# A change to a kernel

A Trainium2 kernel in raw Bass. Each change is traced through the code before it is run; then its result is given, and at the end why.

## The inputs

From the reference program:

~~~python
kernel_name = 'mk_perceiver_d2_seqx_r4_9c1bb4'
~~~

The reference program's inputs, by name, type and shape:

~~~text
x: float32 [1, 256, 512]
ctx_2048: float32 [1, 4096, 512]
mask_BxS2_bk0: bool [1, 4096]
L0_attn_wq: float32 [512, 512]
L0_attn_wk: float32 [512, 512]
L0_attn_wv: float32 [512, 512]
L0_attn_wo: float32 [512, 512]
L0_ffn_gate_w: float32 [32, 512]
L0_ffn_w11: float32 [32, 256, 512]
L0_ffn_w33: float32 [32, 256, 512]
L0_ffn_w22: float32 [32, 512, 256]
L0_ffn_sw1: float32 [512, 512]
L0_ffn_sw2: float32 [512, 512]
L0_ffn_sw3: float32 [512, 512]
L1_attn_Wq: float32 [2048, 512]
L1_attn_bq: float32 [2048]
L1_attn_Wk: float32 [512, 512]
L1_attn_bk: float32 [512]
L1_attn_Wv: float32 [512, 512]
L1_attn_bv: float32 [512]
L1_attn_Wo: float32 [512, 2048]
L1_attn_bo: float32 [512]
L1_attn_key_weights: float32 [32]
L1_ffn_gate_w: float32 [512, 8]
L1_ffn_w_gate: float32 [8, 512, 352]
L1_ffn_w_up: float32 [8, 512, 352]
L1_ffn_w_down: float32 [8, 352, 512]
L1_ffn_sw_gate: float32 [512, 704]
L1_ffn_sw_up: float32 [512, 704]
L1_ffn_sw_down: float32 [704, 512]
~~~

## The kernel

This version passes the check below. Parts that the changes do not touch are left out, as marked.

~~~python
from contextlib import ExitStack
import concourse.bass as bass
from concourse import mybir
F32 = mybir.dt.float32
BF16 = mybir.dt.bfloat16
F32R = mybir.dt.float32r
ALU = mybir.AluOpType
ACT = mybir.ActivationFunctionType
AX = mybir.AxisListType
P = 128
T = 256
TA = T // P
D = 512
DC = D // P
S2 = 4096
EPS = 1e-5
HIGHEST = 3.4e38
SR = 6
WU = 2 * DC * P + D
XH = 16
XC = T // XH
XS = S2 * D // T
XT = XS // P
XHA = P // XC
XSCALE = 0.25
KR = 3 * XC + 2
# ... lines 27 to 41 stand in the diff
FIRST_BUSY = 18
class Count:
    def __init__(self, sem):
        self.sem, self.n = sem, 0
    def inc(self, ins, by=1):
        ins.then_inc(self.sem, by)
        self.n += by
        return self.n
def size(dt):
    return 2 if dt == BF16 else 1 if dt == mybir.dt.uint8 else 4
class Area:
    def __init__(self, nc, lo, hi):
        self.nc, self.base, self.hi = nc, lo, hi
    def at(self, kib, name, shape, dt=F32):
        n = size(dt)
        for d in shape[1:]:
            n *= d
        assert self.base + kib * 1024 + n <= self.hi, (name, kib, n)
        self.end = kib + n / 1024
        return self.nc.alloc_sbuf_tensor_at(name, shape, dt, offset=self.base + int(kib * 1024))
class Shared:
    pass
class Gates:
    pass
def setup(nc, ctx):
    g = Shared()
    g.nc = nc
    def sb(name, shape, dt=F32):
        return ctx.enter_context(nc.sbuf_tensor(name, shape, dt))
    def sem(name):
        return ctx.enter_context(nc.semaphore(name))
    g.sem = sem
    g.bank = ctx.enter_context(nc.psum_tensor("bank", [P, 8, 512], F32))
    g.ident = sb("ident", [P, P])
    g.identb = sb("identb", [P, P], BF16)
    g.X = sb("X", [P, TA, D])
    g.xn = sb("xn", [P, TA, D])
    g.xnT = sb("xnT", [P, DC, T])
    g.stats = sb("stats", [P, TA, 6])
    g.mv = sb("mv", [P, TA, 2])
    g.rstd = sb("rstd", [P, TA, 1])
    g.var = sb("var", [P, TA, 1])
    g.std = sb("std", [P, TA, 1])
    g.small = sb("head_sums", [P, 8, 2])
    g.rden = sb("head_rden", [P, 4, 2])
    g.warm = sb("warm", [P, 1])
    g.arena_size = 184 * 1024
    slab = ctx.enter_context(nc.sbuf_tensor("slab", [P, g.arena_size // 4], F32))
    g.slab = slab
    base = nc.sbuf_base - g.arena_size
    g.area = Area(nc, base, base + g.arena_size)
    g.ident_ready = sem("ident_ready")
    g.dve_step = Count(sem("dve_step"))
    g.var_ready = sem("var_ready")
    g.std_ready = sem("std_ready")
    g.xn_ready = sem("xn_ready")
    g.xn_turned = sem("xn_turned")
    g.xnT_ready = sem("xnT_ready")
    g.stage = 0
    return g
def norm_dve(g, dve, k, link):
    nc = g.nc
    for a in range(TA):
        ins = nc.vector.bn_stats(g.stats[:, a, :], g.X[:, a, :])
    link(ins)
    for a in range(TA):
        ins = nc.vector.bn_aggr(g.mv[:, a, :], g.stats[:, a, :])
    link(ins)
    nc.vector.tensor_scalar(g.var[:, :, :], g.mv[:, :, 1:2], EPS, None, ALU.add).then_inc(g.var_ready, 1)
    dve.wait_ge(g.std_ready, k + 1)
    link(nc.vector.reciprocal(g.rstd[:, :, :], g.std[:, :, :]))
    if k == 0:
        for a in range(TA):
            ins = nc.vector.tensor_scalar(g.std[:, a, :], g.rstd[:, a, :], g.rstd[:, a, :], None, ALU.mult)
        link(ins)
        for a in range(TA):
            ins = nc.vector.tensor_scalar(g.std[:, a, :], g.std[:, a, :], -0.5, g.var[:, a, :], ALU.mult, ALU.mult)
        link(ins)
        for a in range(TA):
            ins = nc.vector.tensor_scalar(g.rstd[:, a, :], g.std[:, a, :], 1.5, g.rstd[:, a, :], ALU.add, ALU.mult)
        link(ins)
    else:
        link(nc.vector.tensor_tensor(g.std[:, :, :], g.rstd[:, :, :], g.rstd[:, :, :], ALU.mult))
        link(nc.vector.scalar_tensor_tensor(out=g.std[:, :, :], in0=g.std[:, :, :], scalar=-0.5, in1=g.var[:, :, :],
                                            op0=ALU.mult, op1=ALU.mult))
        link(nc.vector.scalar_tensor_tensor(out=g.rstd[:, :, :], in0=g.std[:, :, :], scalar=1.5, in1=g.rstd[:, :, :],
                                            op0=ALU.add, op1=ALU.mult))
    for a in range(TA):
        nc.vector.tensor_scalar(g.xn[:, a, :], g.X[:, a, :], g.mv[:, a, 0:1], g.rstd[:, a, :],
                                ALU.subtract, ALU.mult).then_inc(g.xn_ready, 1)
def norm_act(g, act, k):
    act.wait_ge(g.ident_ready, 2)
    g.nc.scalar.activation(g.warm[:, :], g.ident[:, 0:1], ACT.Sqrt)
    act.wait_ge(g.var_ready, k + 1)
    g.nc.scalar.activation(g.std[:, :, :], g.var[:, :, :], ACT.Sqrt).then_inc(g.std_ready, 1)
def norm_turn_act(g, act, k):
    for a in range(TA):
        act.wait_ge(g.xn_turned, TA * (k - 1) + a + 1)
        g.nc.scalar.copy(g.xnT[:, :, a * P:a * P + P],
                         g.bank[:, 6 + a, :].rearrange("p (d t) -> p d t", d=DC)).then_inc(g.xnT_ready, 1)
def keep_busy(g, times, b):
    wide = g.identb[:, :].unsqueeze(1).to_broadcast([P, 4, P])
    for i in range(times):
        g.nc.tensor.matmul(g.bank[:, b, :], g.identb[:, :], wide, start=True, stop=True)
def norm_turn_pe(g, pe, k):
    keep_busy(g, 8, 5)
    for a in range(TA):
        pe.wait_ge(g.xn_ready, TA * k + a + 1)
        for d in range(DC):
            ins = g.nc.tensor.transpose(g.bank[:, 6 + a, d * P:d * P + P], g.xn[:, a, d * P:d * P + P], g.ident[:, :])
        ins.then_inc(g.xn_turned, 1)
    keep_busy(g, 5, 5)
def cross_attention_0(g, x, ctx_rows, ctx_vt, first_loads):
    nc, sem, bank, ident, X, xn = g.nc, g.sem, g.bank, g.ident, g.X, g.xn
    dve_step = g.dve_step
    at = g.area.at
    kst = at(32, "kst", [P, 2, XK], F32R)
    qst = at(64, "qst", [P, XH, D], F32R)
    probs = at(96, "probs", [P, PR, 512])
    vraw = at(120, "vraw", [P, 2, XT, XC])
    vext = at(128, "vext", [P, 2, XT, 2 * XC])
    kraw = at(144, "kraw", [P, 2, 1024])
    ksplit = at(152, "ksplit", [P, 2, 1024], F32R)
    qsplit = at(160, "qsplit", [P, 2, TA, D], F32R)
    nd = [at(32, "nd0", [P, 4, 2, D]), at(144, "nd1", [P, 4, 2, D])]
    osb = at(168, "osb", [P, 2, D])
    pm = at(172, "pm", [P, 2, 4, 8])
    negmax = at(172.25, "negmax", [P, 2, 4])
# ... lines 170 to 177 stand in the diff
    kraw_loaded = [sem("kraw_loaded0"), sem("kraw_loaded1")]
    vraw_loaded = [sem("vraw_loaded0"), sem("vraw_loaded1")]
    split_step = sem("split_step")
    split_stored = sem("split_stored")
    first_high_stored = sem("first_high_stored")
    stack_lo = [sem("stack_lo0"), sem("stack_lo1")]
    stack_hi = [sem("stack_hi0"), sem("stack_hi1")]
    const_set = sem("const_set")
    v_ready = sem("v_ready")
    qsplit_ready = sem("qsplit_ready")
    pre_scores = sem("pre_scores")
    pre_reduced = sem("pre_reduced")
    negmax_ready = sem("negmax_ready")
    nsplit_step = sem("nsplit_step")
    negmax_turned = sem("negmax_turned")
    negmax_stacked = sem("negmax_stacked")
    scores = sem("scores")
    probs_ready = sem("probs_ready")
    pv_done = sem("pv_done")
    o_copied = sem("o_copied")
    o_stored = [sem("o_stored0"), sem("o_stored1")]
    nd_loaded = [sem("nd_loaded0"), sem("nd_loaded1")]
# ... lines 200 to 211 stand in the diff
        @block.sync
        def _(sp):
            def load_raw(h):
                sp.dma_start(kraw[:, h % 2, :], ctx_rows[h]).then_inc(kraw_loaded[h % 2], 16)
            def load_v(h):
                sp.dma_start(vraw[:, h % 2], ctx_vt[h]).then_inc(vraw_loaded[h % 2], 16)
            def load_nd(h):
                r = XC * (h % XHA)
                sp.dma_start(nd[h // XHA][r:r + XC].rearrange("c g k t -> c (g k) t"),
                             oscratch[h].rearrange("(q c) t -> c q t", c=XC)).then_inc(nd_loaded[h // XHA], 16)
            def store_split(h):
                sp.wait_ge(split_step, 2 * h + 2)
                sp.dma_start(kscratch[h].rearrange("k p n -> p k n"), ksplit[:, :, :].bitcast(F32)).then_inc(split_stored, 16)
            def load_rows(h, half, rows):
                row, part = rows
                keys = kscratch[h, part].rearrange("(c s) n -> c (s n)", c=XC)
                for j in range(2):
                    lo = half * XK // 2
                    sp.dma_start(kst[64 * j + row:64 * j + row + XC, h % 2, lo:lo + XK // 2].bitcast(F32),
                                 keys[:, j * XK + lo:j * XK + lo + XK // 2]).then_inc([stack_lo, stack_hi][half][h % 2], 16)
            def load_stack(h, half):
                if half == 0:
                    sp.wait_ge(split_stored, 16 * h + 16)
                if h >= 2:
                    sp.wait_ge(scores, XT * (h - 2) + XT // 2 * (half + 1))
                for rows in K_ROWS:
                    load_rows(h, half, rows)
            def load_q(h):
                for row, part in Q_ROWS:
# ... lines 241 to 246 stand in the diff
            sp.wait_ge(split_step, 1)
            sp.dma_start(kscratch[0, 0], ksplit[:, 0, :].bitcast(F32)).then_inc(first_high_stored, 16)
            sp.wait_ge(split_step, 2)
            sp.dma_start(kscratch[0, 1], ksplit[:, 1, :].bitcast(F32)).then_inc(split_stored, 16)
            sp.wait_ge(first_high_stored, 16)
            load_rows(0, 0, K_ROWS[0])
            load_rows(0, 0, K_ROWS[2])
            sp.wait_ge(split_stored, 16)
            load_rows(0, 0, K_ROWS[1])
            sp.wait_ge(stack_lo[0], 192)
            load_stack(0, 1)
            sp.wait_ge(qsplit_ready, 4)
            for h in range(XH):
                if h < XH - 1:
# ... lines 261 to 275 stand in the diff
                if h < XH - 2:
                    sp.wait_ge(split_step, 2 * h + 2)
                    load_raw(h + 2)
                    sp.wait_ge(v_ready, h + 1)
                    load_v(h + 2)
                if 3 <= h < 7:
                    first_loads(sp, h - 3)
            sp.wait_ge(o_stored[0], 16 * XH // 2)
            sp.wait_ge(nd_set, 2)
            load_nd(XH - 2)
            sp.wait_ge(scores, XT * (XH - 1))
            for h in range(XHA):
                load_nd(h)
        @block.gpsimd
        def _(pool):
            for j in range(2):
                nc.gpsimd.memset(qst[64 * j + 32:64 * j + 34, 0, :].bitcast(F32), 0.0).then_inc(const_set, 1)
            pool.wait_ge(const_set, 2)
            nc.gpsimd.memset(ident[:, :], 0.0).then_inc(g.ident_ready, 1)
            pool.wait_ge(g.ident_ready, 1)
            nc.gpsimd.affine_select(out=ident[:, :], in_=ident[:, :], compare_op=ALU.not_equal, fill=1.0, base=0,
                                    pattern=[[-1, P]], channel_multiplier=1).then_inc(g.ident_ready, 1)
            pool.wait_ge(g.ident_ready, 2)
            for j in range(2):
                nc.gpsimd.memset(kst[64 * j + 32:64 * j + 34, 0, 0:XK // 2].bitcast(F32), 1.0).then_inc(const_set, 1)
            pool.wait_ge(const_set, 4)
            def split(h):
                pool.wait_ge(kraw_loaded[h % 2], h // 2 * 16 + 16)
                if h > 0:
                    pool.wait_ge(split_stored, 16 * h)
                    if h == 1:
                        pool.wait_ge(first_high_stored, 16)
                    nc.gpsimd.tensor_copy(ksplit[:, 0, :], kraw[:, h % 2, :]).then_inc(split_step, 1)
                pool.wait_ge(split_step, 2 * h + 1)
                nc.gpsimd.tensor_tensor(ksplit[:, 1, :], kraw[:, h % 2, :], ksplit[:, 0, :].bitcast(F32),
                                        ALU.subtract).then_inc(split_step, 1)
            def values(h):
                pool.wait_ge(vraw_loaded[h % 2], h // 2 * 16 + 16)
                if h >= 2:
                    pool.wait_ge(pv_done, XG * (h - 1))
                nc.gpsimd.tensor_copy(vext[:, h % 2, :, 0:XC], vraw[:, h % 2]).then_inc(v_ready, 1)
            split(0)
            pool.wait_ge(qsplit_ready, 4)
            pool.wait_ge(split_step, 2)
            for j in range(2):
                nc.gpsimd.memset(kst[64 * j + 32:64 * j + 34, 0, XK // 2:XK].bitcast(F32), 1.0).then_inc(const_set, 1)
            pool.wait_ge(const_set, 6)
            split(1)
            pool.wait_ge(split_step, 4)
            for j in range(2):
                nc.gpsimd.memset(kst[64 * j + 32:64 * j + 34, 1, :].bitcast(F32), 1.0).then_inc(const_set, 1)
# ... lines 327 to 336 stand in the diff
            values(0)
# ... lines 338 to 349 stand in the diff
                if h < XH - 2:
                    split(h + 2)
        @block.vector
        def _(dve):
            def link(ins):
                dve.wait_ge(dve_step.sem, dve_step.inc(ins))
            dve.wait_ge(x_loaded, 16)
            norm_dve(g, dve, 0, link)
            for a in range(TA):
                dve.wait_ge(g.xn_ready, a + 1)
# ... lines 360 to 378 stand in the diff
            rows = ident[:, :].rearrange("p (e c) -> p c e", e=4)
            nc.vector.memset(select[:, 0, 0:XC], 0.0)
            nc.vector.tensor_reduce(select[:, 0, XC:], rows[:, 0:XC, :], AX.X, ALU.add)
            for n in range(2):
                ins = nc.vector.tensor_reduce(select[:, 1, n * XC:n * XC + XC], rows[:, XC:, :], AX.X, ALU.add)
            ins.then_inc(nd_set, 1)
            for a in (1, 0):
                dve.wait_ge(nd_loaded[a], 16 * (XHA - a))
                for q in range(1, 4):
                    link(nc.vector.tensor_tensor(nd[a][:, 0], nd[a][:, 0], nd[a][:, q], ALU.add))
                link(nc.vector.reciprocal(nd[a][:, 1, 1, :], nd[a][:, 0, 1, :]))
                link(nc.vector.tensor_tensor(nd[a][:, 0, 0, :], nd[a][:, 0, 0, :], nd[a][:, 1, 1, :], ALU.mult))
                link(nc.vector.tensor_tensor(X[:, a, :], X[:, a, :], nd[a][:, 0, 0, :], ALU.add))
            dve.wait_ge(last_summed, 1)
            link(nc.vector.reciprocal(last_rden[96:P, :], bank[96:P, 0, :]))
            dve.wait_ge(last_summed, 2)
            link(nc.vector.tensor_tensor(last_num[96:P, :], bank[96:P, 1, :], last_rden[96:P, :], ALU.mult))
            nc.vector.tensor_tensor(X[96:P, 1, :], X[96:P, 1, :], last_num[96:P, :], ALU.add).then_inc(x_final, 1)
            dve.wait_ge(x_final, 1)
        @block.scalar
        def _(act):
            def copy_o(h):
                act.wait_ge(pv_done, XG * (h + 1))
# ... lines 402 to 410 stand in the diff
            nc.scalar.copy(ksplit[:, 0, :], kraw[:, 0, :]).then_inc(split_step, 1)
            act.wait_ge(g.var_ready, 1)
            nc.scalar.activation(g.std[:, :, :], g.var[:, :, :], ACT.Sqrt).then_inc(g.std_ready, 1)
            for row, part in Q_ROWS:
                act.wait_ge(qsplit_ready, part + 1)
# ... lines 416 to 426 stand in the diff
                    nc.scalar.activation(probs[:, (XT * h + n) % PR, :], bank[:, bank_of(h, n), :], ACT.Exp,
                                         scale=XSCALE).then_inc(probs_ready, 1)
                    if n == 4 and h > 0:
                        copy_o(h - 1)
# ... lines 431 to 444 stand in the diff
                    if r == 0:
                        pe.wait_ge(stack_lo[h % 2], 192 * (h // 2 + 1))
                        pe.wait_ge(const_set, 4 if h == 0 else 10)
                    if r == 16:
                        pe.wait_ge(stack_hi[h % 2], 96 * (h // 2 + 1))
                        pe.wait_ge(const_set, 6)
                    if h > 0 or r >= 2:
                        pe.wait_ge(pre_reduced, XP * h + r - 1)
                ins = nc.tensor.matmul(bank[:, 2 * (r % 2) + j, :], qst[64 * j:64 * j + KR, h, tt * P:tt * P + P],
                                       kst[64 * j:64 * j + KR, h % 2, c * 512:c * 512 + 512], start=True, stop=True)
# ... lines 455 to 470 stand in the diff
                cols = slice(D // 2 * half, D // 2 * half + D // 2)
                if half == 0:
                    pe.wait_ge(probs_ready, XT * h + 4 * q + 4)
                    if q == 0:
                        pe.wait_ge(v_ready, h + 1)
                        if h > 0:
                            pe.wait_ge(o_copied, h)
                for e in range(4):
                    n = 4 * q + e
                    ins = nc.tensor.matmul(bank[32 * e:32 * e + 32, 6, cols], vext[:, h % 2, chunk(n), :], probs[:, (XT * h + n) % PR, cols],
                                           start=q == 0 and half == 0, stop=q == XG - 1 and half == 1)
                if half == 1:
                    ins.then_inc(pv_done, 1)
            def pv_group(h, q):
                pe.wait_ge(probs_ready, XT * h + 4 * q + 4)
                if q == 0:
                    pe.wait_ge(v_ready, h + 1)
                    pe.wait_ge(o_copied, h)
                for e in range(4):
                    n = 4 * q + e
                    ins = nc.tensor.matmul(bank[32 * e:32 * e + 32, 6, :], vext[:, h % 2, chunk(n), :], probs[:, (XT * h + n) % PR, :],
                                           start=q == 0, stop=q == XG - 1)
                ins.then_inc(pv_done, 1)
            def late_score(h, n):
                s = n - 2 * LAGP
                if s >= 0:
                    score(h, s)
                elif h > 0:
                    score(h - 1, XT + s)
            def late_values(h, i):
                q, half = divmod(i - LAGP - 1 - PVLAG, 2)
                if q >= 0:
                    pv(h, q, half)
                elif h > 0:
                    pv(h - 1, XG + q, half)
            def keep_busy(times):
                for i in range(times):
                    for j in range(2):
                        nc.tensor.matmul(bank[:, 2 + j, :], qst[64 * j:64 * j + KR, XH - 2, 0:P],
                                         kst[64 * j:64 * j + KR, (XH - 1) % 2, 0:512], start=True, stop=True)
# ... lines 511 to 517 stand in the diff
                    pre(0, r, j)
# ... lines 519 to 543 stand in the diff
                    keep_busy(1)
                late_values(last, i)
            for q in range(XG + VLAG):
                if q < XG:
                    for e in range(4):
                        score(last, 4 * q + e)
                    keep_busy(2 - q % 2)
                if q == 0:
                    late_values(last, LAGP)
                elif q == 1:
                    late_values(last, LAGP + 1)
                    late_values(last, LAGP + 2)
                if q >= VLAG:
                    pv_group(last, q - VLAG)
            pe.wait_ge(nd_set, 3)
            pe.wait_ge(o_copied, XH)
            for n in (1, 0):
                nc.tensor.matmul(bank[96:P, 1 - n, :], select[:, n, :], osb[:, 1, :], start=True, stop=True).then_inc(last_summed, 1)
def self_attention(g, k, name, heads, dk, q_tiles, kv_tile_of, v_col_of, pairs, w, wo_high, wo_rest, table, kw, bias, area_at,
                   turned_sb, late, job_banks, turn_banks, fills, wo_slot, wo_early, w_loaded, tables_loaded, wo_loaded, first_loads, later_loads, ahead):
    nc, sem, bank, X = g.nc, g.sem, g.bank, g.X
    per = P // dk
    NQ = q_tiles * P
    NP = heads // 2
    jobs = [("k", 0, a) for a in range(TA)] + [("v", 0, a) for a in range(TA)]
    jobs += [("q", c, a) for c in range(NQ // 512) for a in range(TA)]
    J = len(jobs)
    EARLY = J - late
    at = lambda kib, what, shape: area_at(kib, f"{name}_{what}", shape)
    qtok = at(0, "qtok", [P, TA, NQ])
    kib = TA * NQ * 4 / 1024
    ktok = at(kib, "ktok", [P, TA, 512])
    vtok = at(kib + 4, "vtok", [P, TA, 512])
    rot = at(kib + 8, "rot", [P, 3, 2, 512])
    qT = at(kib + 20, "qT", [P, q_tiles, T])
    kT = at(2 * kib + 20, "kT", [P, 4, T])
    soft = at(2 * kib + 24, "soft", [P, SR, 3 * P])
    aohi = area_at(0, f"{name}_aohi", [P, q_tiles, T], F32R)
    aolo = area_at(kib + 20, f"{name}_aolo", [P, q_tiles, T], F32R)
    nmax = g.small[:, 0:4]
    denom = g.small[:, 4:8]
    rden = g.rden
    proj_done = sem(name + "_proj_done")
    rot_step = Count(sem(name + "_rot_step"))
    rotated = sem(name + "_rotated")
    v_copied = sem(name + "_v_copied")
    turned = sem(name + "_turned")
    turn_copied = sem(name + "_turn_copied")
    s_ready = sem(name + "_s_ready")
    maxed = sem(name + "_maxed")
    exp_done = sem(name + "_exp_done")
    inverted = sem(name + "_inverted")
    normed = sem(name + "_normed")
    p_turned = sem(name + "_p_turned")
    pt_copied = sem(name + "_pt_copied")
    pv_done = sem(name + "_pv_done")
    ao_hi = sem(name + "_ao_hi")
    ao_lo = sem(name + "_ao_lo")
    wo_hi = sem(name + "_wo_hi")
    wo_lo = sem(name + "_wo_lo")
    out_done = sem(name + "_out_done")
    rot_jobs = [j for j, (kind, c, a) in enumerate(jobs) if kind != "v"]
    v_jobs = [j for j, (kind, c, a) in enumerate(jobs) if kind == "v"]
    RJ = len(rot_jobs)
    RE = RJ - late - (1 if late else 0)
    TE = RE - (1 if late else 0)
    first_ahead, pieces = ahead[4:]
    def ends_tile(m):
        return 0 <= m < NP and (2 * m + 2) % per == 0
    def wo_tile_at(i):
        return i * q_tiles // NP if i < NP and i * q_tiles % NP == 0 else None
    with nc.Block() as block:
        @block.sync
        def _(sp):
            first_loads(sp)
            if later_loads:
                sp.wait_ge(proj_done, J)
                later_loads(sp)
        @block.tensor
        def _(pe):
# ... lines 624 to 642 left out
            def turn(r):
                kind, c, a = jobs[rot_jobs[r]]
                pe.wait_ge(rotated, r + 1)
                if r >= 2:
                    pe.wait_ge(turn_copied, r - 1)
                src = (ktok if kind == "k" else qtok)[:, a, 512 * c:512 * c + 512]
                for f in range(4):
                    ins = nc.tensor.transpose(bank[:, turn_banks[r], f * P:f * P + P], src[:, f * P:f * P + P], g.ident[:, :])
                ins.then_inc(turned, 1)
# ... lines 652 to 664 left out
            def turn_probs(n, fill):
# ... lines 666 to 669 left out
                for f in range(3):
                    ins = nc.tensor.transpose(bank[:, 2 + n % 2, f * P:f * P + P], soft[:, n % SR, f * P:f * P + P], g.ident[:, :])
# ... lines 672 to 700 left out
            for j in range(EARLY):
                may_project(j)
                project(j, range(DC))
                while r < RJ and rot_jobs[r] <= j - 2:
                    turn(r)
                    r += 1
            if not late:
                for r in range(r, RJ):
                    turn(r)
                    keep_busy(g, 6, 7)
            pe.wait_ge(v_copied, TA)
            for i in range(NP + 5):
                if late and 0 <= i - 1 < RJ - TE:
                    turn(TE + i - 1)
# ... lines 715 to 719 left out
                elif i < 3:
# ... lines 721 to 732 left out
        def _(dve):
            def link(ins):
                dve.wait_ge(g.dve_step.sem, g.dve_step.inc(ins))
            norm_dve(g, dve, k, link)
            def rotate(r):
# ... lines 738 to 741 left out
                if bias is not None:
                    row = bias[kind][:, 512 * c:512 * c + 512]
                    dve.wait_ge(rot_step.sem, rot_step.inc(nc.vector.tensor_tensor(rot[:, 2, r % 2, :], src, row, ALU.add)))
                    src = rot[:, 2, r % 2, :]
                tab = table[kind]
                cos = tab[:, a, 0, :].unsqueeze(1).to_broadcast([P, 512 // dk, dk])
# ... lines 748 to 754 left out
                for t in range(2):
                    s1 = sin[:, :, t].unsqueeze(1).to_broadcast([P, 512 // dk, dk // 2])
# ... lines 757 to 759 left out
                if kind == "q" and kw is not None:
                    n = rot_step.inc(nc.vector.tensor_tensor(rot[:, 0, r % 2, :], rot[:, 0, r % 2, :], rot[:, 1, r % 2, :], ALU.add))
                    dve.wait_ge(rot_step.sem, n)
                    f = kw[:, 512 // dk * c:512 // dk * (c + 1)].unsqueeze(2).to_broadcast([P, 512 // dk, dk])
# ... lines 764 to 834 left out
        def _(act):
            norm_act(g, act, k)
            norm_turn_act(g, act, k)
            def copy_turn(r):
# ... lines 839 to 841 left out
                nc.scalar.copy(dst[:, 4 * c:4 * c + 4, a * P:a * P + P],
# ... lines 843 to 850 left out
            def copy_turned(n):
# ... lines 852 to 854 left out
                nc.scalar.copy(turned_sb[n % 4][:, :], bank[:, 2 + n % 2, 0:3 * P]).then_inc(pt_copied, 1)
            def high_ao(m):
                q = 2 * m // per
                act.wait_ge(pv_done, 2 * m + 2)
                nc.scalar.copy(aohi[:, q, :], bank[:, 4 + q % 2, 0:T]).then_inc(ao_hi, 1)
            def high_ahead(piece):
# ... lines 861 to 864 left out
                ins = nc.scalar.copy(rings.hi[k][j][:, cols], raw[k][:, j, cols])
                if half == 1:
                    ins.then_inc(rings.w_hi, 1)
            def high_wo(q):
# ... lines 869 to 873 left out
                nc.scalar.copy(wo_high[:, wo_slot(q), :], w["o"][:, q, :]).then_inc(wo_hi, 1)
# ... lines 875 to 906 left out
def experts(g, k, name, E, width, choose, gate_w, gate_loaded, raw, raw_loaded, wall, cb, parts_at, rings, AHEAD, DONE,
            first_loads, later_loads, out=None):
    nc, sem, bank, X = g.nc, g.sem, g.bank, g.X
# ... lines 910 to 912 left out
    at = lambda kib, what, shape, dt=F32: g.area.at(kib, f"{name}_{what}", shape, dt)
# ... lines 914 to 970 left out
    def place(s, j):
        return (U * s + j) % 4
# ... lines 973 to 977 left out
    def cut_high(act, n, s, j):
# ... lines 979 to 982 left out
        nc.scalar.copy(hi[s % R][j][:, :], raw[s % 2][:, j, :]).then_inc(w_hi, 1)
# ... lines 984 to 987 left out
    with nc.Block() as block:
# ... lines 989 to 1013 left out
        def _(pe):
# ... lines 1015 to 1024 left out
            def down(n, s, j, last=False):
                u, r = n * U + j, rows[j]
                b = place(s, j)
                dn = 2 * DC * P
                pe.wait_ge(act_ready, u + 1)
                for a in range(TA):
                    for p, (l, w) in enumerate(((ahi, hi[s % R][j]), (alo, hi[s % R][j]), (ahi, lo[s % R][j]))):
                        ins = nc.tensor.matmul(bank[:, 4 + a, :], l[0:r, b, a * P:a * P + P], w[0:r, dn:dn + D],
                                               start=isinstance(n, int) and n == 0 and j == 0 and p == 0, stop=last and p == 2,
                                               skip_group_check=True)
                ins.then_inc(down_done, 1)
            def step(n, s, j):
                b, u, r = place(s, j), n * U + j, rows[j]
# ... lines 1038 to 1047 left out
                if isinstance(n, int) and u == AHEAD - 2:
                    pe.wait_ge(c_ready, 1)
                    for a in range(TA):
                        ins = nc.tensor.transpose(bank[0:E, 7, a * P:a * P + P], gates.c[:, a, :], g.ident[:, :])
# ... lines 1052 to 1054 left out
                elif not (isinstance(n, int) and n == 0):
# ... lines 1056 to 1058 left out
            down(N - 1, (N - 1) % 4, U - 1, last=True)
        @block.scalar
        def _(act):
# ... lines 1062 to 1068 left out
            nc.scalar.copy(xhi[:, :, :], g.xnT[:, :, :]).then_inc(x_hi, 1)
# ... lines 1070 to 1078 left out
            def step(n, s, j):
                b, u, r = place(s, j), n * U + j, rows[j]
# ... lines 1081 to 1087 left out
                nc.scalar.copy(ahi[0:r, b, :], acts[0:r, b % 2, :]).then_inc(act_hi, 1)
# ... lines 1089 to 1092 left out
        def _(dve):
            def link(ins):
                dve.wait_ge(g.dve_step.sem, g.dve_step.inc(ins))
# ... lines 1096 to 1103 left out
            def gate():
                dve.wait_ge(z_ready, 1)
                if choose == "softmax":
                    link(nc.vector.tensor_copy(G.z[:, :, :], bank[:, 6, 0:TA * E].rearrange("p (a e) -> p a e", a=TA)))
                    link(nc.vector.tensor_reduce(G.one[:, :, :], G.z[:, :, :], AX.X, ALU.max))
                    nc.vector.tensor_tensor(G.t[:, :, :], G.z[:, :, :], G.one[:, :, :].to_broadcast([P, TA, E]),
# ... lines 1110 to 1113 left out
                    link(nc.vector.tensor_tensor(G.s[:, :, :], G.s[:, :, :], G.one[:, :, :].to_broadcast([P, TA, E]), ALU.mult))
# ... lines 1115 to 1119 left out
                def keep_top(out, val, n, top):
# ... lines 1121 to 1123 left out
                    least = G.m8[:, :, top - 1:top].to_broadcast([P, TA, n])
# ... lines 1125 to 1129 left out
                    link(nc.vector.tensor_tensor(pre, pre, G.one[:, :, :].to_broadcast([P, TA, n]), ALU.add))
# ... lines 1131 to 1136 left out
                else:
# ... lines 1138 to 1141 left out
                    for op, row in ((ALU.mult, G.m), (ALU.add, G.g8)):
                        for a in range(TA):
                            link(nc.vector.tensor_tensor(z4[:, a], z4[:, a], row[:, a, :].unsqueeze(2).to_broadcast([P, 8, 4]), op))
# ... lines 1145 to 1148 left out
                    link(nc.vector.tensor_tensor(G.c[:, :, :], G.c[:, :, :], G.one[:, :, :].to_broadcast([P, TA, E]), ALU.mult))
# ... lines 1150 to 1153 left out
            def step(n, s, j):
                b, u, r = place(s, j), n * U + j, rows[j]
# ... lines 1156 to 1180 left out
def cross_attention_1(g, k, ctxT, ctxT_loaded, ctx_chunks, mask, first_loads, later_loads):
    nc, sem, bank, X = g.nc, g.sem, g.bank, g.X
    at = g.area.at
# ... lines 1184 to 1224 left out
    with nc.Block() as block:
# ... lines 1226 to 1237 left out
        def _(pe):
# ... lines 1239 to 1251 left out
            def turn(i):
                pe.wait_ge(exp_done, TA * (i * MP // MI) + TA)
                if i >= 2:
                    pe.wait_ge(p_lo, i - 1)
                for t in range(2):
                    for a in range(TA):
                        ins = nc.tensor.transpose(bank[:, 4 + i % 2, t * T + a * P:t * T + a * P + P],
                                                  pr[:, a, (2 * i + t) * P:(2 * i + t + 1) * P], g.ident[:, :])
                ins.then_inc(p_turned, 1)
# ... lines 1261 to 1273 left out
            for i in range(MI + 1):
                if i < MI:
                    turn(i)
# ... lines 1277 to 1279 left out
        def _(dve):
            def link(ins):
                dve.wait_ge(g.dve_step.sem, g.dve_step.inc(ins))
# ... lines 1283 to 1311 left out
            for i in range(MI):
# ... lines 1313 to 1317 left out
                elif i % 2 and 3 <= i < MI - 1:
# ... lines 1319 to 1327 left out
        def _(act):
            def cut_high(c):
# ... lines 1330 to 1333 left out
                elif c >= MC + 2:
                    act.wait_ge(pv_done, 2 * (c - MC - 1))
                nc.scalar.copy(whi[c % 2][:, :, :], x[:, :, :]).then_inc(w_hi, 1)
# ... lines 1337 to 1343 left out
            for a in range(TA):
                act.wait_ge(g.xn_turned, TA * (k - 1) + a + 1)
                nc.scalar.copy(xhi[:, :, a * P:a * P + P],
# ... lines 1347 to 1351 left out
            for i in range(MI):
# ... lines 1353 to 1355 left out
                nc.scalar.copy(phi[:, i % 4].rearrange("p t n -> p (t n)"), bank[:, 4 + i % 2, :]).then_inc(p_hi, 1)
# ... lines 1357 to 1359 left out
                elif i % 2:
# ... lines 1361 to 1372 left out
        sem, at = g.sem, g.area.at
# ... lines 1374 to 1454 left out
def kernel(**inputs):
# ... lines 1456 to 1494 left out
    arrays = {
        "x": v["x"].reshape(T, D),
        "ctx_rows": ctx.reshape(XH, P, 1024),
        "ctx_vt": c(ctx.reshape(XH, XC, XT, P).transpose(0, 3, 2, 1)),
# ... lines 1499 to 1522 left out
    ins = {n: nc.dram_tensor(n, a.shape, mybir.dt.from_np(a.dtype), kind="ExternalInput").ap() for n, a in arrays.items()}
# ... lines 1524 to 1527 left out
~~~

## The check

Each version is built for the chip and then run in the instruction-level simulator with its race detector on. The run must end, and the outputs must be finite and agree with the reference within bounds. A version can fail by a data race, a semaphore race, a deadlock, NaN or inf, wrong values, a read of memory that it has not written, or a refusal by the build. The simulator fills memory that was never written with NaN and refuses most reads of bytes that still belong to an earlier tile.

## Change 1, to the kernel above

~~~diff
--- before.py
+++ after.py
@@ -27,15 +27,12 @@
 XK = XS // 2
 XP = XT // 2
 XG = XT // 4
-XSLOTS = XT + 1
 PR = 12
 K_ROWS = [(0, 0), (XC, 1), (2 * XC + 2, 0)]
 Q_ROWS = [(0, 0), (XC, 0), (2 * XC + 2, 1)]
-NSW = 98
 LAGP = 7
 PVLAG = 2
-TURN_UNIT = 4
-TURN_AT = 2 * (XP + TURN_UNIT - LAGP)
+FIRST_V = LAGP + 1 + PVLAG
 S_BANKS = [4, 5, 7]
 LAST_BANKS = [0, 1, 4, 5, 7]
 VLAG = 2
@@ -170,8 +167,8 @@
     select = at(174.625, "select", [P, 2, 2 * XC])
     last_num = at(176, "last_num", [P, D])
     last_rden = at(178, "last_rden", [P, D])
-    identr = at(172.5, "identr", [P, P], F32R)
-    nsplit = at(173, "nsplit", [P, 4, NSW], F32R)
+    nsplit = at(172.5, "nsplit", [P, 2, 32], F32R)
+    nturned = at(172.75, "nturned", [P, 2, 32], F32R)
     kscratch = nc.dram_tensor("kscratch", [XH, 2, P, 1024], F32, kind="Internal").ap()
     oscratch = nc.dram_tensor("oscratch", [XH, P, D], F32, kind="Internal").ap()
     x_loaded = sem("x_loaded")
@@ -200,12 +197,10 @@
     nd_set = sem("nd_set")
     last_summed = sem("last_summed")
     x_final = sem("x_final")
-    def place(n):
-        return n if n < TURN_AT else n + 1
-    def s_bank(h, slot):
-        return S_BANKS[(XSLOTS * h + slot) % 3]
+    def s_bank(h, n):
+        return S_BANKS[(XT * h + n) % 3]
     def bank_of(h, n):
-        return LAST_BANKS[n % len(LAST_BANKS)] if h == XH - 1 else s_bank(h, place(n))
+        return LAST_BANKS[n % len(LAST_BANKS)] if h == XH - 1 else s_bank(h, n)
     def chunk(n):
         return n % 2 * (XT // 2) + n // 2
     with nc.Block() as block:
@@ -241,6 +236,13 @@
                     for j in range(2):
                         sp.dma_start(qst[64 * j + row:64 * j + row + XC, h, :].bitcast(F32),
                                      qsplit[XC * (h % XHA):XC * (h % XHA) + XC, part, h // XHA, :].bitcast(F32)).then_inc(stack_lo[h % 2], 16)
+            def stack_negmax(h):
+                sp.wait_ge(negmax_turned, h + 1)
+                blocks = nturned[:, h % 2, :].bitcast(F32).rearrange("(q r) c -> r q c", q=4)
+                for j in range(2):
+                    row = 64 * j + 32
+                    sp.dma_start(qst[row:row + 2, h, :].bitcast(F32).rearrange("w (t q c) -> w t q c", t=4, q=4),
+                                 blocks[0:8].rearrange("(w t) q c -> w t q c", w=2)).then_inc(negmax_stacked, 16)
             sp.dma_start(X[:, :, :], x.rearrange("(a p) d -> p a d", p=P)).then_inc(x_loaded, 16)
             load_raw(0)
             load_raw(1)
@@ -261,15 +263,19 @@
                     store_split(h + 1)
                     load_stack(h + 1, 0)
                     load_q(h + 1)
+                    if h > 0:
+                        stack_negmax(h)
                     load_stack(h + 1, 1)
                 if h == 0:
                     load_v(0)
                     load_v(1)
+                    stack_negmax(0)
                 if h == XH - 1:
                     sp.wait_ge(o_stored[0], 16 * (XH // 2 - 1))
                     sp.wait_ge(o_stored[1], 16 * (XH // 2 - 1))
                     for n in range(XHA, XH - 2):
                         load_nd(n)
+                    stack_negmax(h)
                 if h > 0:
                     sp.wait_ge(o_copied, h)
                     sp.dma_start(oscratch[h - 1], osb[:, (h - 1) % 2, :]).then_inc(o_stored[(h - 1) % 2], 16)
@@ -327,10 +333,8 @@
             for j in range(2):
                 nc.gpsimd.memset(qst[64 * j + 32:64 * j + 34, 1:XH, :].bitcast(F32), 0.0).then_inc(const_set, 1)
             pool.wait_ge(const_set, 10)
-            nc.gpsimd.tensor_copy(identr[:, :], ident[:, :]).then_inc(g.ident_ready, 1)
+            nc.gpsimd.tensor_copy(g.identb[:, :], ident[:, :]).then_inc(g.ident_ready, 1)
             pool.wait_ge(g.ident_ready, 3)
-            nc.gpsimd.tensor_copy(g.identb[:, :], ident[:, :]).then_inc(g.ident_ready, 1)
-            pool.wait_ge(g.ident_ready, 4)
             nc.gpsimd.memset(nsplit[:, :, :].bitcast(F32), 0.0).then_inc(const_set, 1)
             nc.gpsimd.memset(vext[:, :, :, XC:], 1.0).then_inc(const_set, 1)
             pool.wait_ge(const_set, 12)
@@ -338,12 +342,11 @@
             pool.wait_ge(v_ready, 1)
             for h in range(XH):
                 pool.wait_ge(negmax_ready, h + 1)
-                if h > 0:
-                    pool.wait_ge(negmax_turned, h)
-                both = negmax[:, h % 2, :].unsqueeze(2).to_broadcast([P, 4, 2])
-                nc.gpsimd.tensor_copy(nsplit[:, :, 32:97:64], both).then_inc(nsplit_step, 1)
+                if h >= 2:
+                    pool.wait_ge(negmax_turned, h - 1)
+                nc.gpsimd.tensor_copy(nsplit[:, h % 2, 0:4], negmax[:, h % 2, :]).then_inc(nsplit_step, 1)
                 pool.wait_ge(nsplit_step, 2 * h + 1)
-                nc.gpsimd.tensor_tensor(nsplit[:, :, 33:98:64], both, nsplit[:, :, 32:97:64].bitcast(F32),
+                nc.gpsimd.tensor_tensor(nsplit[:, h % 2, 4:8], negmax[:, h % 2, :], nsplit[:, h % 2, 0:4].bitcast(F32),
                                         ALU.subtract).then_inc(nsplit_step, 1)
                 if h < XH - 1:
                     values(h + 1)
@@ -360,19 +363,21 @@
                 nc.vector.tensor_copy(qsplit[:, 0, a], xn[:, a, :]).then_inc(qsplit_ready, 1)
                 dve.wait_ge(qsplit_ready, 2 * a + 1)
                 nc.vector.tensor_tensor(qsplit[:, 1, a], xn[:, a, :], qsplit[:, 0, a].bitcast(F32), ALU.subtract).then_inc(qsplit_ready, 1)
-            def stack_negmax(h):
-                dve.wait_ge(negmax_turned, h + 1)
-                nc.vector.tensor_copy(qst[96:98, h, :], bank[96:98, s_bank(h - 1, TURN_AT), :]).then_inc(negmax_stacked, 1)
+            def turn_negmax(h):
+                dve.wait_ge(nsplit_step, 2 * h + 2)
+                if h >= 2:
+                    dve.wait_ge(negmax_stacked, 32 * (h - 1))
+                nc.vector.transpose(nturned[:, h % 2, :], nsplit[:, h % 2, :]).then_inc(negmax_turned, 1)
             for h in range(XH):
                 for r in range(XP):
-                    if h >= 1 and r == TURN_UNIT:
-                        stack_negmax(h - 1)
+                    if h >= 1 and r == 1:
+                        turn_negmax(h - 1)
                     dve.wait_ge(pre_scores, XP * h + r + 1)
                     nc.vector.tensor_reduce(pm[:, h % 2, r % 4, r // 4:r // 4 + 1], bank[:, 2 * (r % 2):2 * (r % 2) + 2, :],
                                             AX.XY, ALU.max).then_inc(pre_reduced, 1)
                 dve.wait_ge(pre_reduced, XP * (h + 1))
                 nc.vector.tensor_reduce(negmax[:, h % 2, :], pm[:, h % 2], AX.X, ALU.max, negate=True).then_inc(negmax_ready, 1)
-            stack_negmax(XH - 1)
+            turn_negmax(XH - 1)
             dve.wait_ge(split_stored, 16 * XH)
             nc.vector.memset(nd[1][96:P, :, 0, :], 0.0).then_inc(nd_set, 1)
             nc.vector.memset(nd[1][96:P, :, 1, :], 1.0).then_inc(nd_set, 1)
@@ -402,9 +407,6 @@
                 if h >= 2:
                     act.wait_ge(o_stored[h % 2], h // 2 * 16)
                 nc.scalar.copy(osb[:, h % 2, :], bank[:, 6, :]).then_inc(o_copied, 1)
-            def stack_negmax(h):
-                act.wait_ge(negmax_turned, h + 1)
-                nc.scalar.copy(qst[32:34, h, :], bank[32:34, s_bank(h - 1, TURN_AT), :]).then_inc(negmax_stacked, 1)
             act.wait_ge(g.ident_ready, 2)
             nc.scalar.activation(g.warm[:, :], ident[:, 0:1], ACT.Sqrt)
             act.wait_ge(kraw_loaded[0], 16)
@@ -416,11 +418,8 @@
                 for j in range(2):
                     nc.scalar.dma_start(qst[64 * j + row:64 * j + row + XC, 0, :].bitcast(F32),
                                         qsplit[0:XC, part, 0, :].bitcast(F32)).then_inc(stack_lo[0], 16)
-            stack_negmax(0)
             for h in range(XH):
                 for n in range(XT):
-                    if n == TURN_AT and h < XH - 1:
-                        stack_negmax(h + 1)
                     act.wait_ge(scores, XT * h + n + 1)
                     if n % 4 == 0 and not (h == 0 and n < PR):
                         act.wait_ge(pv_done, XG * h + n // 4 + 1 - PR // 4)
@@ -431,14 +430,6 @@
             copy_o(XH - 1)
         @block.tensor
         def _(pe):
-            def turn(h):
-                pe.wait_ge(nsplit_step, 2 * h + 2)
-                if h > 0:
-                    pe.wait_ge(probs_ready, XT * (h - 1) + TURN_AT - 2)
-                for tt in range(4):
-                    ins = nc.tensor.matmul(bank[0:NSW, s_bank(h - 1, TURN_AT), tt * P:tt * P + P], nsplit[:, tt, :], identr[:, :],
-                                           start=True, stop=True)
-                ins.then_inc(negmax_turned, 1)
             def pre(h, r, j):
                 c, tt = r // 4, r % 4
                 if j == 1:
@@ -455,16 +446,14 @@
                 if j == 0:
                     ins.then_inc(pre_scores, 1)
             def score(h, n):
-                m, j, slot = n // 2, n % 2, place(n)
+                m, j = n // 2, n % 2
                 if n == 0:
-                    pe.wait_ge(negmax_stacked, 2 * h + 2)
+                    pe.wait_ge(negmax_stacked, 32 * (h + 1))
                 if h == XH - 1:
                     if n >= 2:
                         pe.wait_ge(probs_ready, XT * h + n + 1 - len(LAST_BANKS))
-                elif slot == TURN_AT + 3:
-                    pe.wait_ge(negmax_stacked, 2 * h + 4)
-                elif h > 0 or slot >= 3:
-                    pe.wait_ge(probs_ready, XT * h + (slot if slot < TURN_AT + 3 else slot - 1) - 2)
+                elif h > 0 or n >= 3:
+                    pe.wait_ge(probs_ready, XT * h + n - 2)
                 nc.tensor.matmul(bank[:, bank_of(h, n), :], kst[64 * j:64 * j + KR, h % 2, m * P:m * P + P],
                                  qst[64 * j:64 * j + KR, h, :], start=True, stop=True).then_inc(scores, 1)
             def pv(h, q, half):
@@ -511,7 +500,7 @@
             def first_busy(times, h):
                 for i in range(times):
                     for j in range(2):
-                        nc.tensor.matmul(bank[:, 4 + j, :], qst[64 * j:64 * j + KR, h, 0:P], kst[64 * j:64 * j + KR, h, 0:512],
+                        nc.tensor.matmul(bank[:, 4 + j, :], kst[64 * j:64 * j + KR, h, 0:P], kst[64 * j:64 * j + KR, h, 0:512],
                                          start=True, stop=True)
             for r in range(XP):
                 for j in (1, 0):
@@ -519,25 +508,23 @@
                 if r >= FIRST_BUSY:
                     first_busy(3, 0)
             pe.wait_ge(const_set, 12)
-            pe.wait_ge(g.ident_ready, 3)
             for h in range(XH - 1):
                 for i in range(XP):
-                    if i == TURN_UNIT:
-                        turn(h)
                     for e in range(2):
                         late_score(h, 2 * i + e)
                         pre(h + 1, i, 1 - e)
+                        if e == 0 and i == FIRST_V + 1:
+                            late_values(h, FIRST_V)
                     if h == 0 and i < LAGP:
                         first_busy(3, 1)
                     elif h == 0 and i < LAGP + 1 + PVLAG:
                         for n in range(2):
                             nc.tensor.matmul(bank[:, 6, :], qst[0:KR, 1, 0:P], kst[0:KR, 1, 0:512], start=True, stop=True)
-                    late_values(h, i)
+                    if i != FIRST_V:
+                        late_values(h, i)
             last = XH - 1
             pe.wait_ge(pre_reduced, XP * XH)
             for i in range(LAGP):
-                if i == TURN_UNIT:
-                    turn(last)
                 for e in range(2):
                     late_score(last, 2 * i + e)
                 if i % 2 == 0:
~~~

### Trace

1. Hunks in order.
 - Constants: `XSLOTS`, `NSW`, `TURN_UNIT`, `TURN_AT` go; `FIRST_V = LAGP + 1 + PVLAG` = 10.
 - Buffers: `identr` goes; `nsplit` becomes [P,2,32] at 172.5; `nturned` [P,2,32] is new at 172.75.
 - `s_bank` counts 64 scores a head, and `place` goes.
 - SP: new `stack_negmax`, two DMAs from `nturned` to `qst` rows 32:34 and 96:98, placed in the head loop.
 - Pool: `ident_ready` ends at 3; `nsplit` halves go to columns 0:4 and 4:8 of buffer h%2.
 - DVE: `turn_negmax`, a 32x32 transpose at r == 1, replaces the PSUM copy.
 - ACT: its `stack_negmax` and two calls go.
 - PE: `turn` goes; score waits change; `first_busy` uses `kst` as weights; the first value step moves to i == 11.

2. Space. XC=16, XS=8192, XT=64, XP=32, XG=16. `nsplit` is 2·32·4 = 256 bytes, 172.5 to 172.75; `nturned` ends at 173. `pm` ends at 172.25 and `negmax` takes 32 bytes after it; `select` starts at 174.625. No overlap among these buffers.

3. Is the new layout the same as the old one? Pool writes high parts in columns 0:4 (tt) and low parts in 4:8. The DVE transpose works on 32x32 blocks, so `nturned[32q+r, c] = nsplit[32q+c, r]`. Source partition is 32q+4w+t; destination is row w, column 128t+32q+c. Query index in `pre` is `tt*P` + partition, which is 128t+32q+c. High lands in row 32 and low in row 33, facing the ones in `kst`; j=1 serves 96:98. The logical mapping is right.

4. Are all transposed bytes written? `memset(nsplit[:, :, :].bitcast(F32), 0.0)` covers both buffers, and `pool.wait_ge(const_set, 12)` precedes the first copy: 10 plus the two memsets. Both operands of the transpose are SBUF, 4-byte, same start quadrant. The Trainium skill describes this transpose as 32x32 blocks in SBUF with both dimensions multiples of 32, which 128 by 32 satisfies.

5. Is the DMA source legal? `blocks[0:8].rearrange("(w t) q c -> w t q c", w=2)` steps 4 partitions in dim 0, one in t and 32 in q. The Trainium skill's DMA page says that an SBUF-side pattern whose non-leading dim steps whole partitions builds and runs, but on silicon takes the partition from dim 0 only. Read that way, t=1 would start 256 bytes later in the row, at the end of `nturned`, and q=1 8 KiB later. The flat reading of the access pattern reaches the intended partitions. The skill does not say which reading the simulator takes. On the chip this is a real defect; in this check it is an open risk, with E, F or G as the consequence. It is not a build refusal by the skill's account.

6. Score banks. `(64h+n)%3` is continuous over heads, so score n reuses the bank of n-3. `probs_ready, XT*h + n - 2` means exp n-3 has completed. At h=0, n<3 needs no wait: banks 4 and 5 held only `first_busy` output, and nothing printed in this block uses bank 7 earlier. Last head: n=2 takes bank 4 and waits for 958, exp of head 14, n=61; (896+61)%3=0 is bank 4. n=3 waits 959 for n=62 (957+1=958, 958%3=1, bank 5). n=4 waits 960 for n=63, bank 7. Exact. n=0,1 use banks 0,1, behind `pre_reduced, XP * XH`.

7. Buffer reuse. Pool rewrites `nsplit` buffer h%2 after `negmax_turned, h - 1`, so head h-2's transpose has finished. DVE rewrites `nturned` after `negmax_stacked, 32 * (h - 1)`, so both DMAs of heads 0..h-2 must be in. `negmax` buffer h-1 is rewritten at the end of DVE head h+1, after `nsplit_step, 2 * h + 2`; closed.

8. Can increments of a later head meet a `negmax_stacked` wait? Head h-1's DMAs are issued after `load_stack(h, 0)`, whose `scores, XT*(h-2)+32` follows PE's `negmax_stacked, 32*(h-1)` for head h-2. So head h-2 is complete before head h-1 is issued. For head 1's DMAs the wait is scores 32, after head 0's 32. For head 15, `turn_negmax(15)` follows all of pre(15); PE issues those through i=31 of loop 14, and score(14,0) at i=7 waited for 480. No mixing.

9. Does SP deadlock at head 0? SP issues both halves for head 1, load_q(1), load_v(0) and load_v(1), then waits `negmax_turned` 1. DVE needs pre(1,0), available at PE i=0, and `nsplit_step` 2. Pool's `values(0)` needs `vraw_loaded`, issued earlier. PE keeps going until score(0,0) at i=7. Closed.

10. Middle head h=5. SP: `store_split(6)` needs split_step 14, from Pool iteration 4; `load_stack(6,0)` needs scores 4·64+32, made at PE i=22 of loop 4. Then `stack_negmax(5)` needs DVE's turn at r==1 of head 6, after pre(6,0), whose loads and `load_q` precede it. `load_stack(6,1)` needs score(4,63), issued at i=6, before score(5,0) waits at i=7. Pool writes `nsplit` for 5 before `values(6)` and split(7). No cycle.

11. Last head. At h=15, `o_stored` 112 on each is heads 0..13, all stored by iteration 14. `load_nd(8..13)` waits for nothing further, then `stack_negmax(15)` needs `turn_negmax(15)`, which needs Pool's nsplit 32. DVE then goes on to `nd_set`; SP needs that only later. Score(15,0) waits 512 = 16·32.

12. Does the DMA overwrite `qst` zeros that `pre` still needs? The DMA for head h follows negmax of head h, hence every `pre_reduced` of head h, hence both matmuls. `first_busy(3,1)` now reads `kst` only, loaded behind `stack_lo[1]` and const_set 10. The bank 6 filler reads `qst` head 1 at i=7..9 of loop 0; PE program order puts it before the later pre(1,...), so before that head's negmax DMA. Closed.

13. Moved value step. At i=10 `late_values` is skipped; at i=11 pv(h,0,0) is issued after score(h,8), then pv(h,0,1) at the end. Score(h,8) needs exp 5, which follows copy_o(h-1), needing pv_done 16h; pv(h-1,15,1) ran at i=9. Exp 12 needs pv(h,0), and the first score that needs exp 12 is score 15 at i=14. No cycle; the order inside bank 6 is kept.

14. `ident_ready` is now at most 3. The printed waits are 1, 2 and Pool's 3. `identb` is used first in a later block's printed code; any wait for 4 would be in left-out lines.

15. Weighing. Semaphores, banks and reuse close with exact counts. The riskiest new access is the DMA with partition steps in dims t and q. `blocks[0:8].rearrange(...)` names the right bytes in the flat reading, and the chip rule is silicon behaviour that a simulator working on access patterns may not apply. The forecast is a pass, with that DMA as the main way to fail.

Verdict before the run: it passes the check (chance of passing: 66 in 100).

### Result

The version was refused by the build.

~~~text
AssertionError: Cannot rearrange SBTensorHandle or PSumTensorHandle across different partitions
  line 1420, in perceiver: cross_attention_0(g, ins["x"], ins["ctx_rows"], ins["ctx_vt"], loads_a)
  line 207, in cross_attention_0: @block.sync
  line 272, in _: stack_negmax(0)
  line 241, in stack_negmax: blocks = nturned[:, h % 2, :].bitcast(F32).rearrange("(q r) c -> r q c", q=4)
~~~

## Trying a fix

The build stops at `stack_negmax(0)`. Change 1's line `blocks = nturned[:, h % 2, :].bitcast(F32).rearrange("(q r) c -> r q c", q=4)` splits the 128 partitions of an SBUF tensor into q and r, which the message forbids. The next split, `"(w t) q c -> w t q c"`, repeats the slip. Step 5 saw the partition steps but wrongly ruled out a build refusal. A repair must carry partition 32q+4w+t to row w, columns 128t+32q onward, with partitions only in dim 0 on the SBUF side. DRAM can be regrouped freely, as `load_rows` does with `kscratch`. Four plain slices `nturned[32*q:32*q+8]` fill columns 32q to 32q+31 of an 8 by 128 scratch, whose rows 4w+t read back as two rows of 512. The reads need a wait on all four stores.

~~~diff
--- before.py
+++ after.py
@@ -171,4 +171,5 @@
     nturned = at(172.75, "nturned", [P, 2, 32], F32R)
     kscratch = nc.dram_tensor("kscratch", [XH, 2, P, 1024], F32, kind="Internal").ap()
+    nscratch = nc.dram_tensor("nscratch", [XH, 8, P], F32, kind="Internal").ap()
     oscratch = nc.dram_tensor("oscratch", [XH, P, D], F32, kind="Internal").ap()
     x_loaded = sem("x_loaded")
@@ -188,4 +189,5 @@
     nsplit_step = sem("nsplit_step")
     negmax_turned = sem("negmax_turned")
+    negmax_stored = sem("negmax_stored")
     negmax_stacked = sem("negmax_stacked")
     scores = sem("scores")
@@ -239,9 +241,12 @@
             def stack_negmax(h):
                 sp.wait_ge(negmax_turned, h + 1)
-                blocks = nturned[:, h % 2, :].bitcast(F32).rearrange("(q r) c -> r q c", q=4)
+                for q in range(4):
+                    sp.dma_start(nscratch[h, :, 32 * q:32 * q + 32],
+                                 nturned[32 * q:32 * q + 8, h % 2, :].bitcast(F32)).then_inc(negmax_stored, 16)
+                sp.wait_ge(negmax_stored, 64 * (h + 1))
                 for j in range(2):
                     row = 64 * j + 32
-                    sp.dma_start(qst[row:row + 2, h, :].bitcast(F32).rearrange("w (t q c) -> w t q c", t=4, q=4),
-                                 blocks[0:8].rearrange("(w t) q c -> w t q c", w=2)).then_inc(negmax_stacked, 16)
+                    sp.dma_start(qst[row:row + 2, h, :].bitcast(F32),
+                                 nscratch[h].rearrange("(w t) n -> w (t n)", w=2)).then_inc(negmax_stacked, 16)
             sp.dma_start(X[:, :, :], x.rearrange("(a p) d -> p a d", p=P)).then_inc(x_loaded, 16)
             load_raw(0)
~~~

Each SBUF side is now a plain slice, and the four stores fill all 8 by 128 words of a head's scratch before the wait for 64 per head passes. The two loads still raise `negmax_stacked` by 32, so every later count stands, and `nturned` reuse stays covered. The new wait needs only DMAs already issued, so it closes no cycle. Risks are one more semaphore and the F32R transpose in the vector block, which the refused build may not have reached. Chance of passing: 76 in 100.

The patched version was refused by the build.

~~~text
DOES NOT COMPILE: (StreamTranspose: I-1066)Source Kernel "kernel:"File "kernel.py",line 375 [INTERNAL_ERROR] [NCC_IXCG864] ISA check failed
 6# 0x0000564A728EC59B in bin/walrus_driver
[cut]
~~~

### A second try, on top of the first

The first fault is gone: the rearrange assertion no longer appears, and code generation now refuses an instruction that it hid. The message names `StreamTranspose: I-1066` at line 375 with `ISA check failed`; the rest is cut and names no field. The patched line is `nc.vector.transpose(nturned[:, h % 2, :], nsplit[:, h % 2, :])` in `turn_negmax`, brought in by change 1. Both operands are [128, 32] in SBUF, whole 32x32 blocks from partition 0, so the shape fits. What stands out is the dtype: both buffers are declared F32R. The likely cause is that this instruction does not take F32R. A repair must move the same 4-byte words as F32. Bitcasting both operands here keeps Pool's F32R-rounded writes; the DMA already reads `nturned` as F32.

~~~diff
--- before.py
+++ after.py
@@ -373,5 +373,5 @@
                 if h >= 2:
                     dve.wait_ge(negmax_stacked, 32 * (h - 1))
-                nc.vector.transpose(nturned[:, h % 2, :], nsplit[:, h % 2, :]).then_inc(negmax_turned, 1)
+                nc.vector.transpose(nturned[:, h % 2, :].bitcast(F32), nsplit[:, h % 2, :].bitcast(F32)).then_inc(negmax_turned, 1)
             for h in range(XH):
                 for r in range(XP):
~~~

A transpose only moves words, so F32 views of both buffers should carry the rounded high and low parts unchanged to the scratch and on to `qst`, which is already filled through F32 views. Addresses, counts and the space total do not change. The cut message leaves the refused field unproved, so another property of the transpose could be at fault. The simulator has also not yet run the new waits or judged the DMAs. Both doubts weigh less than the dtype evidence. Chance of passing: 80 in 100.

The patched version passed the check.

The build now accepts F32 views where it refused F32R ones, so the run confirms the dtype reading of the second try and shows that the new waits close. It was not run on a chip. The patch cures both faults and keeps the DVE transpose and the SP stacking. It gives up the direct copy: each head takes six DMAs instead of two, and SP waits for four of them in between.

## Why change 1 failed

Two build rules decide. The assertion shows that an on-chip tensor's partition dimension may not be split across later dimensions; the Trainium skill's DMA page likewise says that an SBUF-side access pattern takes its partitions from dim 0 only. The runs show that the DVE transpose takes these buffers as F32, not F32R. Before the change, PE matmuls turned the values and copies kept their partitions, so neither rule came into play.

On a chip. The build refuses this version, so no program exists and nothing reaches a chip.

The trace in hindsight. Step 5 went wrong. It cited the dim 0 rule for `blocks[0:8].rearrange("(w t) q c -> w t q c", w=2)` but passed over the earlier "(q r) c -> r q c", the line that was refused, and closed with "It is not a build refusal by the skill's account". That an access pattern "builds and runs" does not show that this builder's `rearrange` accepts every partition split. Step 15 then forecast a pass on an assumed flat reading.

The printed kernel gave a hint: `load_nd` rearranges `nd[h // XHA][r:r + XC]` with "c g k t -> c (g k) t", leaving the partition dimension whole, and does its blocking on the DRAM side with "(q c) t -> c q t".

Step 4 checked the transpose for memory, element width and quadrant, and counted "4-byte" as enough. It did not ask whether the instruction takes F32R, the dtype of both buffers.

Step 9 ran SP's head 0 through the negmax stacking and checked only its semaphores. Step 3's index mapping was right, and the patched version keeps it.

To carry over. When a change adds a `rearrange` on an SBUF or PSUM tensor, check whether it splits the partition dimension and moves a piece of it into a later dimension; in raw Bass the builder refuses that on an SBTensorHandle or PSumTensorHandle, as the message puts it, and the skill's dim 0 rule says partitions can be reached only through the first dimension. When a change adds an instruction, check its operands' dtypes as well as their widths: F32 and F32R are both 4 bytes, yet this transpose was accepted only as F32.
